# A change to a kernel

A Trainium2 kernel in Tile for eight cores. Each change is traced through the code before it is run; then its result is given, and at the end why.

## The inputs

From the reference program:

~~~python
kernel_name = 'mk_seq_postln_d1_jaxref_r4_19c1e3'
~~~

The reference program's inputs, by name, type and shape, before any split over the cores:

~~~text
L0_attn_x: bfloat16 [4, 1024, 512]
L0_attn_w_qkv: bfloat16 [512, 6144]
L0_attn_w_o: bfloat16 [2048, 512]
L0_ffn_router_w: bfloat16 [32, 512]
L0_ffn_e_bias: bfloat16 [32]
L0_ffn_W_gate: bfloat16 [32, 512, 256]
L0_ffn_W_up: bfloat16 [32, 512, 256]
L0_ffn_W_down: bfloat16 [32, 256, 512]
L0_ffn_shared_gate: bfloat16 [512, 512]
L0_ffn_shared_up: bfloat16 [512, 512]
L0_ffn_shared_down: bfloat16 [512, 512]
~~~

## The kernel

This version passes the check below. Parts that the changes do not touch are left out, as marked.

~~~python
import numpy as np
import ml_dtypes
import concourse.bass as bass
import concourse.tile as tile
from concourse import mybir
_N_CORES = 8
F32 = mybir.dt.float32
BF = mybir.dt.bfloat16
I32 = mybir.dt.int32
U32 = mybir.dt.uint32
ALU = mybir.AluOpType
ACT = mybir.ActivationFunctionType
AX = mybir.AxisListType
GROUPS = [list(range(8))]
ALL8 = ("core_a", "core_b", "hbm")
B, S, D = 4, 1024, 512
# ... lines 17 to 22 stand in the diff
        "L0_ffn_W_gate": (ALL8, None, None),
        "L0_ffn_W_up": (ALL8, None, None),
        "L0_ffn_W_down": (ALL8, None, None),
    }
def _consts():
    bf = ml_dtypes.bfloat16
    c = {}
    c["ident"] = np.eye(128, dtype=np.float32).astype(bf)
    t = np.arange(128)
    c["upper"] = (t[:, None] <= t[None, :]).astype(np.float32).astype(bf)
    pb, pj, pr = t // 32, (t % 32) // 8, t % 8
    blk = pb * 8 + pr
    c["tri"] = ((pj[:, None] == pj[None, :]) & (blk[:, None] < blk[None, :])).astype(np.float32).astype(bf)
    sl = np.arange(640)
    stab = np.where((sl[None, :] // CAP) == pj[:, None], sl[None, :] % CAP, -1)
    c["stab"] = stab.astype(np.float32).astype(bf)
# ... lines 39 to 61 left out
            if r < p:
                ltm[p, :, r] = 1.0
    c["sel"] = sel.reshape(8, 32, 256).astype(bf)
    c["ltm"] = ltm
    return c
def _weave(main, *fills):
    for step, _ in enumerate(main):
        for start, per, g, *end in fills:
            if step >= start and (not end or step < end[0]):
                for _ in range(per):
                    next(g, None)
def _drain(*gens):
    live = list(gens)
    while live:
        for g in list(live):
            try:
# ... lines 78 to 83 stand in the diff
            p = p()
        if p is not None and hasattr(p, "__next__"):
# ... lines 86 to 91 stand in the diff
def kernel(tc: tile.TileContext, ins: dict, outs: list) -> None:
    nc = tc.nc
    out = outs[0]
    x, wqkv, wo = ins["L0_attn_x"], ins["L0_attn_w_qkv"], ins["L0_attn_w_o"]
    rw, eb = ins["L0_ffn_router_w"], ins["L0_ffn_e_bias"]
    wg, wu, wd = ins["L0_ffn_W_gate"], ins["L0_ffn_W_up"], ins["L0_ffn_W_down"]
    sg, su, sd = ins["L0_ffn_shared_gate"], ins["L0_ffn_shared_up"], ins["L0_ffn_shared_down"]
    cst = _consts()
    cd = {k: nc.inline_tensor(np.ascontiguousarray(v), name="cst_" + k) for k, v in cst.items()}
    pid = nc.sync.partition_id()
    pid_act = nc.scalar.partition_id()
    x1_dram = nc.dram_tensor("x1_all", [B * S, D], BF)
    y_dram = [nc.dram_tensor(f"y_all{i}", [E * CAP, D], BF) for i in range(3)]
    from contextlib import ExitStack
    with ExitStack() as st:
        cp = st.enter_context(tc.tile_pool(name="const", bufs=1))
        wp = st.enter_context(tc.tile_pool(name="wts", bufs=1))
        big = st.enter_context(tc.tile_pool(name="big", bufs=1))
        sm = st.enter_context(tc.tile_pool(name="small", bufs=2))
        keep = st.enter_context(tc.tile_pool(name="keep", bufs=1))
        psS = st.enter_context(tc.tile_pool(name="psS", bufs=2, space=bass.MemoryType.PSUM))
        psO = st.enter_context(tc.tile_pool(name="psO", bufs=1, space=bass.MemoryType.PSUM))
        psM = st.enter_context(tc.tile_pool(name="psM", bufs=2, space=bass.MemoryType.PSUM))
        def pipeline(slow):
            def cload(name, shape, dt, src=None):
                t = cp.tile(shape, dt, name="c_" + name)
                nc.sync.dma_start(out=t[:], in_=cd[name][:, :] if src is None else src)
                return t
            ident = cload("ident", [128, 128], BF)
            xn0 = big.tile([128, 8, D], BF, name="xn", tag="xn", bufs=2)
# ... lines 122 to 131 left out
            wv_sb = big.tile([128, 4, 2048], BF, name="wv_sb", tag="wvx", bufs=1)
# ... lines 133 to 139 left out
            rwn = big.tile([32, D], BF, name="rwn", tag="pr", bufs=8)
# ... lines 141 to 161 left out
            def load_router():
                ps = psM.tile([128, 4, 32], BF, name="pm")
                for c in range(4):
                    nc.tensor.transpose(ps[:, c, :], rwn[:, c * 128:(c + 1) * 128], ident[:32, :32])
                nc.vector.tensor_copy(rwT[:], ps[:])
            def load_T(w, name, dst):
                n = big.tile([128, 4, 512], BF, name="wnat", tag="xn", bufs=2)
                nc.sync.dma_start(out=n[:], in_=w.rearrange("(c p) d -> p c d", p=128))
                t = wp.tile([128, 4, 512], BF, name=name)
                dst.append(t)
                yield from _wait(6)
                for dk in range(4):
                    p = psM.tile([128, 512], BF, name="pm")
                    for ik in range(4):
                        nc.tensor.transpose(p[:, ik * 128:(ik + 1) * 128], n[:, ik, dk * 128:(dk + 1) * 128], ident[:])
# ... lines 177 to 179 left out
            def load_experts():
                wgu = big.tile([128, 2, 4, 4, 256], BF, name="wgu", tag="wvx", bufs=1)
# ... lines 182 to 192 left out
            xTs = [big.tile([128, 8, 4, 128], BF, name="xT", bufs=2) for b in range(1)]
            def ev(i):
                return nc.vector.tensor_copy if i % 2 else nc.scalar.copy
            def transpose_x0():
                xT = xTs[0]
                for n in range(8):
                    p = psM.tile([128, 512], BF, name="pm")
                    for c in range(4):
                        nc.tensor.transpose(p[:, c * 128:(c + 1) * 128], xn0[:, n, c * 128:(c + 1) * 128], ident[:])
                    ev(n)(xT[:, n, :, :], p[:].rearrange("p (c t) -> p c t", c=4))
            xoT = keep.tile([128, B, 4, 128], BF, name="xoT")
            def transpose_own():
                for b in range(B):
                    p = psM.tile([128, 512], BF, name="pm")
                    for c in range(4):
                        nc.tensor.transpose(p[:, c * 128:(c + 1) * 128], xown[:, b, c * 128:(c + 1) * 128], ident[:])
                    nc.vector.tensor_copy(xoT[:, b, :, :], p[:].rearrange("p (c t) -> p c t", c=4))
            def gather_xT(b):
                xT = big.tile([128, 8, 4, 128], BF, name="xT", bufs=2)
                xTs.append(xT)
# ... lines 213 to 216 left out
            vT = big.tile([128, B, 2, 8, 128], F32, name="vT", bufs=1)
# ... lines 218 to 220 left out
                    p = psM.tile([128, 512], F32, name="pm")
# ... lines 222 to 227 left out
            def project(b):
                xT = xTs[b]
                qks[b] = {}
                for h in range(2):
                    for s2 in (1, 0):
                        t = qks[b][h, s2] = big.tile([128, S], BF, name="qk", bufs=8)
                        for half in range(2):
                            p = psM.tile([128, 512], F32, name="pm")
# ... lines 236 to 251 left out
            def attend(b):
                c4 = c4s[b] = big.tile([128, 8, 4], BF, name="c4", bufs=2)
                rs = sm.tile([128, 2, 8], F32, name="rsum")
# ... lines 255 to 267 left out
                def recip(h, qt):
                    with nc.allow_low_precision(reason="the reciprocal row sums are matmul operands"):
                        nc.vector.reciprocal(rb[:, h, qt:qt + 1], rs[:, h, qt:qt + 1])
                steps = [(h, qt) for h in range(2) for qt in range(8)]
                LAG = 4
                for i, (h, qt) in enumerate(steps):
                    p = scores(b, h, qt)
                    pr = prs[h, qt] = big.tile([128, S], BF, name="pr", tag="pr", bufs=8)
                    if slow:
# ... lines 277 to 279 left out
                        nc.vector.tensor_scalar(nm[:], m[:], -SCALE_QK, None, op0=ALU.mult)
                        nc.scalar.activation(pr[:], p[:], ACT.Exp, bias=nm[:], scale=SCALE_QK, accum_out=rs[:, h, qt:qt + 1])
                    else:
                        nc.scalar.activation(pr[:], p[:], ACT.Exp, scale=SCALE_QK, accum_out=rs[:, h, qt:qt + 1])
# ... lines 284 to 292 left out
                rsums[b] = rs
            def count_safe(b):
                rs = rsums[b]
                ok = sm.tile([128, 16], F32, name="ok")
                ok2 = sm.tile([128, 16], F32, name="ok2")
                cnt = sm.tile([128, 1], F32, name="okc")
                rf = rs[:].rearrange("p h q -> p (h q)")
                nc.vector.tensor_scalar(ok[:], rf, float(2.0 ** -60), None, op0=ALU.is_ge)
                nc.vector.scalar_tensor_tensor(ok2[:], rf, float(2.0 ** 60), ok[:], op0=ALU.is_le, op1=ALU.mult,
                                               accum_out=cnt[:])
                acc = keep.tile([128, 4], F32, name=f"okacc{b}")
                if b == 0:
                    nc.vector.tensor_copy(acc[:], cnt[:].broadcast_to([128, 4]))
                else:
                    nc.vector.tensor_tensor(acc[:], accs[b - 1][:], cnt[:].broadcast_to([128, 4]), op=ALU.add)
                accs.append(acc)
            def exchange_c(b):
                c4 = c4s[b]
                p = psM.tile([4, 8, 128], BF, name="pm")
                for kt in range(8):
                    nc.tensor.transpose(p[:, kt, :], c4[:, kt, :], ident[:])
# ... lines 314 to 322 left out
            def exchange_flags():
                pf = psM.tile([4, 1], F32, name="pm")
                nc.tensor.matmul(pf[:], accs[3][:], ones1[:], start=True, stop=True)
                fs = sm.tile([4, 8, 8], BF, name="fsend", bufs=1)
                nc.vector.tensor_scalar(fs[:], pf[:].unsqueeze(2).broadcast_to([4, 8, 8]), 2048.0 * B - 0.5, None, op0=ALU.is_lt)
                frecv = sm.tile([4, 8, 8], BF, name="frecv", bufs=1)
                with tc.collective(replica_groups=GROUPS, stream="c", shared_outs=[frecv[:]], sems=1) as cc:
                    (s,) = cc.sems
                    inc = cc.remote_dma_broadcast_einops(frecv[:], fs[:], remote_sem=s, rearrange="R p S f -> S p R f")
                    cc.wait_inc(s, inc, acquire=[frecv[:]])
                return frecv
            def layernorm_stats(t):
                stt = sm.tile([128, 6], F32, name="bnst", bufs=4)
                nc.vector.bn_stats(stt[:], t)
                mv = sm.tile([128, 2], F32, name="bnmv", bufs=4)
                nc.vector.bn_aggr(mv[:], stt[:])
                ve = sm.tile([128, 1], F32, name="bnve", bufs=4)
                nc.vector.tensor_scalar(ve[:], mv[:, 1:2], 1e-5, None, op0=ALU.add)
# ... lines 341 to 361 stand in the diff
                for i in range(5):
                    if i < 4:
                        h, half = i // 2, i % 2
                        p = psM.tile([128, 4, 128], F32, name="pm")
                        nc.tensor.matmul(p[:], hsel[:, h, :], crecv[:, half * 4:(half + 1) * 4, :], start=True, stop=True)
                        nc.vector.tensor_tensor(vc[h][:, half * 4:(half + 1) * 4, :], p[:], vT[:, b, h, half * 4:(half + 1) * 4, :], op=ALU.mult)
                    if i >= 1:
                        h, half = (i - 1) // 2, (i - 1) % 2
# ... lines 370 to 380 stand in the diff
                nc.scalar.activation(x1h[:], t[:], ACT.Identity, bias=nmr[:], scale=rs[:])
                x1 = keep.tile([128, D], F32, name=f"x1s{b}")
# ... lines 383 to 389 stand in the diff
                for c in range(4):
                    nc.tensor.transpose(p[:, 4 + c, :], x1l[:, c * 128:(c + 1) * 128], ident[:])
                exchange_x1(b, dict(x1h=x1h))
                x1T = keep.tile([128, 4, 128], BF, name=f"x1T{b}")
# ... lines 394 to 406 stand in the diff
                sc = sm.tile([128, 32], F32, name="r_sc")
                nc.vector.tensor_tensor(sc[:], sc0[:], ebb[:], op=ALU.add)
                v4 = sc[:].rearrange("p (g c) -> p g c", c=4)
                pr6 = sm.tile([128, 8, 6], F32, name="r_p6", bufs=1)
                nc.vector.tensor_tensor(pr6[:, :, 0:3], v4[:, :, 0:3], v4[:, :, 1:4], op=ALU.add)
                nc.vector.tensor_tensor(pr6[:, :, 3:5], v4[:, :, 0:2], v4[:, :, 2:4], op=ALU.add)
# ... lines 413 to 419 stand in the diff
                nc.vector.max_index(gi[:], g8[:], gs[:])
                g3 = sm.tile([128, 8, 3], F32, name="r_g3", bufs=1)
                nc.vector.tensor_tensor(g3[:], iota32[:, 0:8].unsqueeze(2).broadcast_to([128, 8, 3]),
                                        gi[:, 0:3].unsqueeze(1).broadcast_to([128, 8, 3]), op=ALU.is_equal)
                gm = sm.tile([128, 8], F32, name="r_gm")
                nc.vector.reduce_sum(gm[:], g3[:], axis=AX.X)
# ... lines 426 to 432 stand in the diff
                nc.vector.max_index(mi[:], m8[:], mk[:])
# ... lines 434 to 440 stand in the diff
                cT = sm.tile([32, 128], BF, name="cT")
# ... lines 442 to 448 stand in the diff
                ow = sm.tile([128, 4, 32], F32, name="r_ow", bufs=1)
                nc.vector.tensor_tensor(ow[:], oh[:], sc0[:].unsqueeze(1).broadcast_to([128, 4, 32]), op=ALU.mult)
                w4 = sm.tile([128, 4], F32, name="r_w4")
                nc.vector.reduce_sum(w4[:], ow[:], axis=AX.X)
                wsum = sm.tile([128, 1], F32, name="r_ws")
                nc.vector.reduce_sum(wsum[:], w4[:], axis=AX.X)
                nc.vector.tensor_scalar(wsum[:], wsum[:], 1e-20, None, op0=ALU.add)
                wr = sm.tile([128, 1], F32, name="r_wr")
                nc.vector.reciprocal(wr[:], wsum[:])
# ... lines 458 to 465 stand in the diff
                h = big.tile([128, 4, 128], BF, name="sh_h", tag="pr", bufs=8)
                for ik in range(4):
                    pg = psM.tile([128, 2, 128], F32, name="pm")
                    for c in range(4):
                        nc.tensor.matmul(pg[:, 0, :], sgT[:, c, ik * 128:(ik + 1) * 128], x1T[:, c, :], start=(c == 0), stop=(c == 3))
                    for c in range(4):
                        nc.tensor.matmul(pg[:, 1, :], suT[:, c, ik * 128:(ik + 1) * 128], x1T[:, c, :], start=(c == 0), stop=(c == 3))
                    th = sm.tile([128, 128], F32, name="sh_th", bufs=1)
                    nc.scalar.activation(th[:], pg[:, 0, :], ACT.Tanh, scale=0.5)
# ... lines 475 to 487 stand in the diff
                    (s,) = cc.sems
                    inc = cc.remote_dma_broadcast_einops(call[:], tk["cT"][:], remote_sem=s, repeat="R p f -> S p R f")
                    cc.wait_inc(s, inc, acquire=[call[:]])
                return call
            def exchange_x1(b, tk):
                xv = x1_dram[b * S:(b + 1) * S, :].rearrange("(r p) d -> p r d", p=128)
                with tc.collective(replica_groups=GROUPS, stream="v", shared_outs=[xv], sems=1) as cc:
                    (s,) = cc.sems
                    inc = cc.remote_dma_broadcast_einops(xv, tk["x1h"][:], remote_sem=s, repeat="R p f -> S p R f")
                    cc.wait_inc(s, inc, acquire=[xv])
            def positions(b):
                tk, call = tks[b], calls[b]
                p = psM.tile([128, 128], F32, name="pm")
                for r in range(8):
                    nc.tensor.matmul(p[32 * b:32 * b + 32, :], sel[:, r, :], call[:, r, :], start=(r == 0), stop=(r == 7),
                                     tile_position=(0, 32 * b))
                nc.vector.tensor_copy(dtab[32 * b:32 * b + 32, :], p[32 * b:32 * b + 32, :])
                placed.add(b)
            def rows(b):
                tk, call = tks[b], calls[b]
                cnt = call[:, :, 127]
                tmp = sm.tile([32, 8], F32, name="p_tmp")
                pf = sm.tile([32, 1], F32, name="p_pf")
                tot = sm.tile([32, 1], F32, name="p_tot")
                nc.vector.tensor_tensor(tmp[:], cnt, ltm[:], op=ALU.mult)
                nc.vector.reduce_sum(pf[:], tmp[:], axis=AX.X)
                nc.vector.tensor_tensor(pf[:], pf[:], carry[b][:], op=ALU.add)
                nc.vector.reduce_sum(tot[:], cnt, axis=AX.X)
                nc.vector.tensor_tensor(carry[b + 1][:], tot[:], carry[b][:], op=ALU.add)
# ... lines 517 to 523 stand in the diff
                nc.tensor.matmul(pp[:, 0:32], ones32[:], dg[:], start=False, stop=True)
                compact = b >= 2 and not slow
                if compact:
                    st = sm.tile([32, 1], F32, name="p_st", bufs=1)
# ... lines 528 to 533 stand in the diff
                    nc.vector.tensor_tensor(off[:], pb[:], st[:], op=ALU.subtract)
                    ov = sm.tile([32, 1], F32, name="p_ov", bufs=1)
                    nc.vector.tensor_tensor(ov[:], pb[:], new[:], op=ALU.add)
                    ovb = sm.tile([32, 1], BF, name="p_ovb", bufs=1)
# ... lines 538 to 543 stand in the diff
                    tk["over"] = sm.tile([1, 1], F32, name="p_over")
                    nc.vector.tensor_copy(tk["over"][:], po[:])
                pm = sm.tile([128, 4, 32], F32, name="p_pm", bufs=1)
                nc.vector.tensor_tensor(pm[:], tk["oh"][:], pp[:, 0:32].unsqueeze(1).broadcast_to([128, 4, 32]), op=ALU.mult)
                p4 = sm.tile([128, 4], F32, name="p_p4")
                nc.vector.reduce_sum(p4[:], pm[:], axis=AX.X)
                wv = keep.tile([128, 4], F32, name=f"wv{b}")
                nc.vector.scalar_tensor_tensor(wv[:], p4[:], float(CAP), tk["wk"][:], op0=ALU.is_le, op1=ALU.mult)
                rowf = sm.tile([128, 4], F32, name="p_rowf")
                if compact:
                    ob = sm.tile([128, 32], F32, name="p_ob", bufs=1)
                    nc.vector.tensor_tensor(ob[:], pp[:, 32:64], cbase[:], op=ALU.add)
                    nc.vector.tensor_tensor(pm[:], tk["oh"][:], ob[:].unsqueeze(1).broadcast_to([128, 4, 32]), op=ALU.mult)
                    nc.vector.reduce_sum(rowf[:], pm[:], axis=AX.X)
                    nc.vector.tensor_tensor(rowf[:], rowf[:], p4[:], op=ALU.add)
                else:
                    nc.vector.scalar_tensor_tensor(rowf[:], tk["ei"][:], float(CAP), p4[:], op0=ALU.mult, op1=ALU.add)
                nc.vector.tensor_scalar(rowf[:], rowf[:], -1.0, float(E * CAP - 1), op0=ALU.add, op1=ALU.min)
                row = keep.tile([128, 4], I32, name=f"row{b}")
                nc.vector.tensor_copy(row[:], rowf[:])
                nc.vector.tensor_scalar(row[:], row[:], 0, E * CAP - 1, op0=ALU.max, op1=ALU.min)
                tk["wv"], tk["row"] = wv, row
                yield
            def experts(batches, ydst):
                while batches[-1] not in placed:
                    yield
                lo, hi = 32 * batches[0], 32 * (batches[-1] + 1)
                pe = psM.tile([128, 1], F32, name="pm")
# ... lines 572 to 575 left out
                nc.vector.tensor_tensor(en[lo:hi], ex[lo:hi], dtab[lo:hi, 127:128], op=ALU.add)
                dp = sm.tile([128, 129], BF, name="e_dp")
                nc.vector.tensor_scalar(dp[lo:hi, 0:128], dtab[lo:hi, :], ex[lo:hi], 200.0, op0=ALU.add, op1=ALU.min)
                nc.vector.tensor_copy(dp[lo:hi, 128:129], basec[lo:hi])
                ge = big.tile([128, 640], BF, name="e_ge", tag="pr", bufs=8)
                nc.vector.tensor_scalar(ge[lo:hi], stab[lo:hi], ex[lo:hi], None, op0=ALU.is_ge)
                ohs = big.tile([128, 640], BF, name="e_oh", tag="pr", bufs=8)
                nc.vector.scalar_tensor_tensor(ohs[lo:hi], stab[lo:hi], en[lo:hi], ge[lo:hi], op0=ALU.is_lt, op1=ALU.mult)
                yield
                idx = sm.tile([128, 5], I32, name="e_idx")
                xg = big.tile([128, 5, D], BF, name="xg", tag="xn", bufs=2)
                for i in range(5):
                    pg = psM.tile([128, 132], F32, name="pm")
# ... lines 589 to 591 left out
                    nc.vector.tensor_scalar(le[:], pg[:, 0:128], sval[:, i:i + 1], None, op0=ALU.is_le, op1=ALU.add, accum_out=ct[:])
                    nc.vector.tensor_tensor(idx[:, i:i + 1], ct[:], pg[:, 128:129], op=ALU.add)
# ... lines 594 to 598 left out
                yield from _wait(lat["g"])
                xgT = big.tile([128, 4, 640], BF, name="xgT", tag="xn", bufs=2)
                for i in range(5):
                    yield
                    pt = psM.tile([128, 512], BF, name="pm")
                    for c in range(4):
                        nc.tensor.transpose(pt[:, c * 128:(c + 1) * 128], xg[:, i, c * 128:(c + 1) * 128], ident[:])
                    nc.vector.tensor_copy(xgT[:, :, i * 128:(i + 1) * 128], pt[:].rearrange("p (c t) -> p c t", c=4))
                for j in range(4):
# ... lines 608 to 618 left out
                    th = big.tile([128, 2, CAP], F32, name="e_th", tag="pr", bufs=8)
                    nc.scalar.activation(th[:], pG, ACT.Tanh, scale=0.5)
                    tg = big.tile([128, 2, CAP], F32, name="e_tg", tag="pr", bufs=8)
                    nc.vector.scalar_tensor_tensor(tg[:], th[:], 1.0, pG, op0=ALU.add, op1=ALU.mult)
                    hh = big.tile([128, 2, CAP], BF, name="e_h", tag="pr", bufs=8)
                    nc.vector.scalar_tensor_tensor(hh[:], tg[:], 0.5, pU, op0=ALU.mult, op1=ALU.mult)
                    yield
                    ysb = big.tile([80, 2, D], BF, name="ysb", tag="qk", bufs=8)
                    for c in range(2):
                        py = psM.tile([80, D], F32, name="pm")
                        for it in range(2):
                            nc.tensor.matmul(py[:], hh[:, it, c * 80:(c + 1) * 80], wd_sb[:, j, it, :], start=(it == 0), stop=(it == 1))
                        (nc.scalar.copy if c else nc.vector.tensor_copy)(ysb[:, c, :], py[:])
                    yield
                    yv = ydst[:, :].rearrange("(r j c p) d -> j p r c d", r=8, j=4, p=80)[j]
                    with tc.collective(replica_groups=GROUPS, stream="y", shared_outs=[yv], sems=1) as cc:
# ... lines 635 to 645 stand in the diff
                en = sm.tile([128, 1], F32, name="e_en")
                nc.vector.tensor_tensor(en[lo:hi], pe[lo:hi], dtab[lo:hi, 127:128], op=ALU.add)
                ex = sm.tile([128, 1], F32, name="e_ex")
# ... lines 649 to 655 stand in the diff
                nc.vector.tensor_copy(cs[lo:hi], pc[lo:hi])
                ce = sm.tile([128, 1], F32, name="e_ce", bufs=1)
                nc.vector.tensor_tensor(ce[lo:hi], pc[lo:hi], ln[lo:hi], op=ALU.add)
                ge = sm.tile([128, 128], BF, name="e_ge1", bufs=1)
                nc.vector.tensor_scalar(ge[lo:hi], iota128[lo:hi], cs[lo:hi], None, op0=ALU.is_ge)
                oh = sm.tile([128, 128], BF, name="e_oh1", bufs=1)
                nc.vector.scalar_tensor_tensor(oh[lo:hi], iota128[lo:hi], ce[lo:hi], ge[lo:hi], op0=ALU.is_lt, op1=ALU.mult)
# ... lines 663 to 670 stand in the diff
                ct = sm.tile([128, 1], F32, name="e_ct")
                nc.vector.tensor_scalar(le[:], pg[:, 0:128], pidx[:], None, op0=ALU.is_le, op1=ALU.add, accum_out=ct[:])
                idx = sm.tile([128, 1], I32, name="e_idx1", bufs=1)
                nc.vector.tensor_tensor(idx[:], ct[:], pg[:, 128:129], op=ALU.add)
                nc.vector.tensor_scalar(idx[:], idx[:], 0, B * S - 1, op0=ALU.max, op1=ALU.min)
# ... lines 676 to 692 stand in the diff
                    for it in range(2):
                        nc.tensor.matmul(py[:], hs[j][:, it, :], wd_sb[:, j, it, :], start=(j == 0 and it == 0), stop=(j == 3 and it == 1))
                for j in range(4):
                    p = psS.tile([128, 2, 4, 128], F32, name="S")
                    for u in range(2):
                        w = (wg_sb, wu_sb)[u]
                        for it in range(2):
                            for c in range(4):
                                nc.tensor.matmul(p[:, u, it, :], w[:, j, c, it * 128:(it + 1) * 128], xgT[:, c, :], start=(c == 0), stop=(c == 3))
                    if j > 0:
                        down(j - 1)
                    th = big.tile([128, 2, 128], F32, name="e_th", tag="pr", bufs=8)
                    nc.scalar.activation(th[:], p[:, 0, 0:2, :], ACT.Tanh, scale=0.5)
                    tg = big.tile([128, 2, 128], F32, name="e_tg", tag="pr", bufs=8)
                    nc.vector.scalar_tensor_tensor(tg[:], th[:], 1.0, p[:, 0, 0:2, :], op0=ALU.add, op1=ALU.mult)
                    nc.vector.scalar_tensor_tensor(tg[:], tg[:], 0.5, p[:, 1, 0:2, :], op0=ALU.mult, op1=ALU.mult)
# ... lines 709 to 715 stand in the diff
                yv = ydst[0:1024, :].rearrange("(r p) d -> p r d", r=8)
                with tc.collective(replica_groups=GROUPS, stream="y", shared_outs=[yv], sems=1) as cc:
# ... lines 718 to 745 stand in the diff
                with tc.collective(replica_groups=GROUPS, stream="o", shared_outs=[every[:]], sems=1) as cc:
                    (s,) = cc.sems
                    inc = cc.remote_dma_broadcast_einops(every[:], y[:], remote_sem=s, repeat="R p f -> S p R f")
                    cc.wait_inc(s, inc, acquire=[every[:]])
# ... lines 750 to 756 stand in the diff
            def adv(g, n=1):
                for _ in range(n):
                    next(g, None)
            with tc.manual_schedule(engines=eng):
                transpose_x0()
                p0 = project(0)
                adv(p0, 8)
                transpose_own()
                gather_xT(1)
                pv, p1 = project_v(), project(1)
                _weave(attend(0), (0, 2, p0), (4, 1, pv), (8, 1, pv), (8, 1, p1))
                _drain(pv, p1)
                exq = lambda b: _seq(_wait(1), lambda: exchange_c(b), lambda: count_safe(b))
                load_router()
                gather_xT(2)
                wg_sb, wu_sb = load_experts()
                p2, e0, t0 = project(2), exq(0), tokens(0)
                _weave(attend(1), (0, 1, p2), (0, 1, e0), (3, 2, t0, 7), (7, 1, t0), (15, 1, _seq(lambda: positions(0))))
                _drain(p2, t0)
                gather_xT(3)
                p3, e1, t1 = project(3), exq(1), tokens(1)
                lt = _seq(load_T(sg, "sgT", shT), load_T(su, "suT", shT), load_T(sd, "sdT", shT))
                full = _seq(lambda: positions(1), lambda: experts([0, 1], y_dram[0]))
                _weave(attend(2), (0, 1, p3), (0, 1, e1), (3, 2, t1, 7), (7, 1, t1), (0, 1, lt), (9, 1, rows(0)), (15, 2, full))
                _drain(p3, lt, t1)
                e2, t2 = exq(2), tokens(2)
                sh0, r1 = shared(0), rows(1)
                _weave(attend(3), (0, 1, e2), (0, 2, full), (3, 2, t2, 7), (7, 1, t2), (8, 1, r1))
# ... lines 785 to 791 stand in the diff
                    _drain(t2)
                    _drain(r1)
                    _drain(rest)
                    _drain(chain)
                    _drain(sh0)
                    _drain(sh1)
# ... lines 798 to 826 stand in the diff
                    if "over" in tks[b]:
                        nc.vector.tensor_tensor(fl[:], fl[:], tks[b]["over"][:], op=ALU.add)
                flag = sm.tile([1, 1], I32, name="flag")
                nc.vector.tensor_copy(flag[:], fl[:])
            return flag
        flag = pipeline(False)
        unsafe = nc.values_load(flag[0:1, 0:1], min_val=0, max_val=128)
        with tc.If(unsafe > 0):
            pipeline(True)
~~~

## The check

Each version is built for the chip and then run in the instruction-level simulator with its race detector on. The run must end, and the outputs must be finite and agree with the reference within bounds. A version can fail by a data race, a semaphore race, a deadlock, NaN or inf, wrong values, a read of memory that it has not written, or a refusal by the build. The simulator fills memory that was never written with NaN and refuses most reads of bytes that still belong to an earlier tile. Tile gives a tile its slot at its first write; tiles of one tag take their slots in the order in which the code first writes them, while other ready work may be reordered; a deadlock over slots is found when the kernel is built.

## Change 1, to the kernel above

~~~diff
--- before.py
+++ after.py
@@ -17,6 +17,10 @@
 NH, DH = 16, 128
 E, K, I = 32, 4, 256
 CAP = 160
+RS_S = 0.703952253
+RS_A = 2.38924456
+RS_B = 3.0 / RS_S ** 2
+RS_C = 0.5 * RS_S ** 3
 SCALE_QK = 1.0 / float(np.sqrt(np.float32(DH)))
 def input_shard_spec():
     return {
@@ -78,6 +82,22 @@
                 next(g)
             except StopIteration:
                 live.remove(g)
+def _sched(clk, *gens):
+    ready = [clk[0]] * len(gens)
+    live = list(range(len(gens)))
+    while live:
+        i = next((i for i in live if ready[i] <= clk[0] + 1e-6), None)
+        if i is None:
+            clk[0] = min(ready[i] for i in live)
+            continue
+        try:
+            r = next(gens[i])
+        except StopIteration:
+            live.remove(i)
+            continue
+        busy, delay = r if r is not None else (0.5, 0.9)
+        ready[i] = clk[0] + max(busy, delay)
+        clk[0] += busy
 def _seq(*parts):
     for p in parts:
         if callable(p):
@@ -86,6 +106,9 @@
             yield from p
         else:
             yield
+def _until(cond):
+    while not cond():
+        yield 0.0, 0.5
 def _wait(n):
     for _ in range(n):
         yield
@@ -341,21 +364,20 @@
                 y = sm.tile([128, 1], F32, name="bny", bufs=4)
                 sh = sm.tile([128, 1], I32, name="bnsh", bufs=4)
                 nc.vector.tensor_scalar(sh[:], ve[:].bitcast(I32), 1, None, op0=ALU.logical_shift_right)
-                nc.vector.tensor_scalar(y[:].bitcast(I32), sh[:], -1.0, float(0x5F3759DF), op0=ALU.mult, op1=ALU.add)
-                for c in (3.0, 12.0, 768.0):
+                nc.vector.tensor_scalar(y[:].bitcast(I32), sh[:], -1.0, float(0x5F1FFFF9), op0=ALU.mult, op1=ALU.add)
+                for c in (RS_A, RS_B):
                     z = sm.tile([128, 1], F32, name="bnz", bufs=4)
                     nc.vector.scalar_tensor_tensor(z[:], y[:], ve[:], y[:], op0=ALU.mult, op1=ALU.mult)
                     y2 = sm.tile([128, 1], F32, name="bny", bufs=4)
                     nc.vector.scalar_tensor_tensor(y2[:], z[:], c, y[:], op0=ALU.subtract, op1=ALU.mult)
                     y = y2
-                    if c < 700.0:
-                        yield
                 rs = sm.tile([128, 1], F32, name="bnrs", bufs=4)
-                nc.vector.tensor_scalar(rs[:], y[:], -1.0 / 8192.0, None, op0=ALU.mult)
+                nc.vector.tensor_scalar(rs[:], y[:], RS_C, None, op0=ALU.mult)
+                yield 0.1, 3.3
                 return mv, rs
             def tokens(b):
                 while b not in crs:
-                    yield
+                    yield 0.0, 0.5
                 crecv = crs[b]
                 vc = [big.tile([128, 8, 128], BF, name="vc", tag="pr", bufs=8) for _ in range(2)]
                 pa = psO.tile([128, 512], F32, name="pa")
@@ -370,11 +392,10 @@
                         for r in range(half * 4, half * 4 + 4):
                             nc.tensor.matmul(pa[:], vc[h][:, r, :], wo_sb[:, 2 * r + h, :],
                                              start=(i == 1 and r == 0), stop=(i == 4 and r == 7))
-                    yield
+                    yield (0.4, 1.1) if i == 0 else (1.6, 1.6) if i < 4 else (1.2, 1.2)
                 t = sm.tile([128, D], F32, name="tsum", bufs=1)
                 nc.vector.tensor_tensor(t[:], pa[:], xown[:, b, :], op=ALU.add)
                 mv, rs = yield from layernorm_stats(t[:])
-                yield from _wait(lat["ln"])
                 nmr = sm.tile([128, 1], F32, name="x1nmr", bufs=1)
                 nc.vector.scalar_tensor_tensor(nmr[:], mv[:, 0:1], -1.0, rs[:], op0=ALU.mult, op1=ALU.mult)
                 x1h = sm.tile([128, D], BF, name="x1h")
@@ -383,7 +404,7 @@
                 nc.vector.tensor_scalar(x1[:], t[:], mv[:, 0:1], rs[:], op0=ALU.subtract, op1=ALU.mult)
                 x1l = sm.tile([128, D], BF, name="x1l", bufs=1)
                 nc.vector.tensor_tensor(x1l[:], x1[:], x1h[:], op=ALU.subtract)
-                yield from _wait(lat["l2"])
+                yield 0.1, 1.7
                 p = psM.tile([128, 8, 128], BF, name="pm")
                 for c in range(4):
                     nc.tensor.transpose(p[:, c, :], x1h[:, c * 128:(c + 1) * 128], ident[:])
@@ -394,13 +415,13 @@
                 nc.vector.tensor_copy(x1T[:], p[:, 0:4, :])
                 x1lT = sm.tile([128, 4, 128], BF, name="x1lT", bufs=1)
                 nc.scalar.copy(x1lT[:], p[:, 4:8, :])
-                yield from _wait(1)
+                yield 0.8, 1.5
                 pl = psM.tile([128, 32], F32, name="pm")
                 for c in range(8):
                     nc.tensor.matmul(pl[:], (x1T if c < 4 else x1lT)[:, c % 4, :], rwT[:, c % 4, :], start=(c == 0), stop=(c == 7))
-                yield
                 ex = sm.tile([128, 32], F32, name="r_ex")
                 nc.scalar.activation(ex[:], pl[:], ACT.Exp, scale=-1.0)
+                yield 0.4, 0.9
                 nc.vector.tensor_scalar(ex[:], ex[:], 1.0, None, op0=ALU.add)
                 sc0 = sm.tile([128, 32], F32, name="r_sc0")
                 nc.vector.reciprocal(sc0[:], ex[:])
@@ -413,7 +434,7 @@
                 nc.vector.tensor_tensor(pr6[:, :, 5], v4[:, :, 0], v4[:, :, 3], op=ALU.add)
                 gs = sm.tile([128, 8], F32, name="r_gs")
                 nc.vector.reduce_max(gs[:], pr6[:], axis=AX.X)
-                yield
+                yield 0.1, 1.8
                 g8 = sm.tile([128, 8], F32, name="r_g8")
                 gi = sm.tile([128, 8], U32, name="r_gi")
                 nc.vector.max(g8[:], gs[:])
@@ -426,7 +447,7 @@
                 mk = sm.tile([128, 32], F32, name="r_mk")
                 nc.vector.tensor_tensor(mk[:].rearrange("p (g c) -> p g c", c=4), sc[:].rearrange("p (g c) -> p g c", c=4),
                                         gm[:].unsqueeze(2).broadcast_to([128, 8, 4]), op=ALU.mult)
-                yield
+                yield 0.1, 1.0
                 m8 = sm.tile([128, 8], F32, name="r_m8")
                 mi = sm.tile([128, 8], U32, name="r_mi")
                 nc.vector.max(m8[:], mk[:])
@@ -434,7 +455,7 @@
                 oh = keep.tile([128, 4, 32], BF, name=f"oh{b}")
                 nc.vector.tensor_tensor(oh[:], iota32[:].unsqueeze(1).broadcast_to([128, 4, 32]),
                                         mi[:, 0:4].unsqueeze(2).broadcast_to([128, 4, 32]), op=ALU.is_equal)
-                yield from _wait(lat["r"])
+                yield 0.1, 0.8
                 pc = psM.tile([32, 128], F32, name="pm")
                 for k in range(4):
                     nc.tensor.matmul(pc[:], oh[:, k, :], upper[:], start=(k == 0), stop=(k == 3))
@@ -442,7 +463,7 @@
                 nc.vector.tensor_copy(cT[:], pc[:])
                 tk = tks[b] = dict(x1h=x1h, cT=cT, oh=oh, x1s=x1, x1T=x1T)
                 calls[b] = exchange_tok(b, tk)
-                yield
+                yield 0.3, 0.4
                 ei = keep.tile([128, 4], F32, name=f"ei{b}")
                 nc.vector.tensor_copy(ei[:], mi[:, 0:4])
                 tk["ei"] = ei
@@ -458,8 +479,10 @@
                 wk = keep.tile([128, 4], F32, name=f"wk{b}")
                 nc.vector.tensor_scalar(wk[:], w4[:], wr[:], 2.5, op0=ALU.mult, op1=ALU.mult)
                 tk["wk"] = wk
-                yield
+                yield 0.1, 2.4
             def shared(b):
+                while b not in tks:
+                    yield 0.0, 0.5
                 tk = tks[b]
                 sgT, suT, sdT = shT
                 x1T = tk["x1T"]
@@ -475,13 +498,14 @@
                     tg = sm.tile([128, 128], F32, name="sh_tg", bufs=1)
                     nc.vector.scalar_tensor_tensor(tg[:], th[:], 1.0, pg[:, 0, :], op0=ALU.add, op1=ALU.mult)
                     nc.vector.scalar_tensor_tensor(h[:, ik, :], tg[:], 0.5, pg[:, 1, :], op0=ALU.mult, op1=ALU.mult)
-                    yield
-                yield
+                    yield 0.7, 0.8
+                yield 0.0, 0.6
                 pd = psM.tile([128, 512], F32, name="pm")
                 for ik in range(4):
                     nc.tensor.matmul(pd[:], h[:, ik, :], sdT[:, ik, :], start=(ik == 0), stop=(ik == 3))
                 nc.vector.tensor_tensor(tk["x1s"][:], pd[:], tk["x1s"][:], op=ALU.add)
-                yield
+                shd.add(b)
+                yield 1.1, 1.8
             def exchange_tok(b, tk):
                 call = big.tile([32, 8, 128], BF, name="call", bufs=2)
                 with tc.collective(replica_groups=GROUPS, stream="t", shared_outs=[call[:]], sems=1) as cc:
@@ -517,7 +541,7 @@
                 nc.vector.tensor_scalar(pf[:], pf[:], 200.0, None, op0=ALU.min)
                 dg = sm.tile([32, 32], BF, name="p_dg")
                 nc.vector.tensor_scalar(dg[:], ident[:32, :32], pf[:], None, op0=ALU.mult)
-                yield
+                yield 0.1, 1.8
                 pp = psM.tile([128, 64], F32, name="pm")
                 for k in range(4):
                     nc.tensor.matmul(pp[:, 0:32], upper[:], tk["oh"][:, k, :], start=(k == 0), stop=False)
@@ -528,6 +552,7 @@
                     nc.vector.tensor_scalar(st[:], carry[b][:], float(CAP), None, op0=ALU.min)
                     new = sm.tile([32, 1], BF, name="p_new", bufs=1)
                     nc.vector.scalar_tensor_tensor(new[:], carry[b + 1][:], float(CAP), st[:], op0=ALU.min, op1=ALU.subtract)
+                    yield 0.2, 0.8
                     pb = psM.tile([32, 1], F32, name="pm")
                     nc.tensor.matmul(pb[:], slte[:], new[:], start=True, stop=True)
                     off = sm.tile([32, 1], F32, name="p_off", bufs=1)
@@ -538,6 +563,7 @@
                     nc.vector.tensor_scalar(ovb[:], ov[:], 128.5, None, op0=ALU.is_gt)
                     dg2 = sm.tile([32, 32], BF, name="p_dg2", bufs=1)
                     nc.vector.tensor_scalar(dg2[:], ident[:32, :32], off[:], None, op0=ALU.mult)
+                    yield 0.1, 1.4
                     nc.tensor.matmul(pp[:, 32:64], ones32[:], dg2[:], start=True, stop=True)
                     po = psM.tile([1, 1], F32, name="pm")
                     nc.tensor.matmul(po[:], ovb[:], ones32[:, 0:1], start=True, stop=True)
@@ -635,11 +661,11 @@
                         (s,) = cc.sems
                         inc = cc.remote_dma_broadcast_einops(yv, ysb[:], remote_sem=s, repeat="R p c f -> S p R c f")
                         cc.wait_inc(s, inc, acquire=[yv])
-                ready.add(id(ydst))
+                ready[id(ydst)] = clk[0] + 6.0
                 yield
             def experts_last(b, ydst):
                 while b not in placed:
-                    yield
+                    yield 0.0, 0.5
                 lo, hi = 32 * b, 32 * b + 32
                 pe = psM.tile([128, 1], F32, name="pm")
                 nc.tensor.matmul(pe[:hi, :], tri[:hi, :hi], dtab[:hi, 127:128], start=True, stop=True)
@@ -649,7 +675,7 @@
                 nc.vector.tensor_scalar(ex[lo:hi], pe[lo:hi], float(CAP), None, op0=ALU.min)
                 ln = sm.tile([128, 1], BF, name="e_ln", bufs=1)
                 nc.vector.scalar_tensor_tensor(ln[lo:hi], en[lo:hi], float(CAP), ex[lo:hi], op0=ALU.min, op1=ALU.subtract)
-                yield
+                yield 0.1, 1.0
                 pc = psM.tile([128, 1], F32, name="pm")
                 nc.tensor.matmul(pc[:], slt[lo:hi, :], ln[lo:hi, :], start=True, stop=True)
                 cs = sm.tile([128, 1], F32, name="e_cs", bufs=1)
@@ -663,8 +689,7 @@
                 dp = sm.tile([128, 129], BF, name="e_dp")
                 nc.vector.tensor_scalar(dp[lo:hi, 0:128], dtab[lo:hi, :], cs[lo:hi], 255.0, op0=ALU.add, op1=ALU.min)
                 nc.vector.tensor_copy(dp[lo:hi, 128:129], basec[lo:hi])
-                yield
-                yield
+                yield 0.1, 1.5
                 pg = psM.tile([128, 132], F32, name="pm")
                 nc.tensor.matmul(pg[:, 0:129], oh[lo:hi, :], dp[lo:hi, :], start=True, stop=True)
                 le = sm.tile([128, 128], F32, name="e_le", bufs=1)
@@ -676,17 +701,19 @@
                 xg = big.tile([128, D], BF, name="xg1", tag="pr", bufs=8)
                 nc.gpsimd.indirect_dma_start(out=xg[:], out_offset=None, in_=x1_dram[:, :],
                                              in_offset=bass.IndirectOffsetOnAxis(ap=idx[:, 0:1], axis=0))
+                yield 0.2, 0.2
                 pk = psM.tile([128, 4, 128], F32, name="pm")
                 for j in range(4):
                     nc.tensor.matmul(pk[:, j, :], jrow[lo:hi, j, :], oh[lo:hi, :], start=True, stop=True)
                 mask = sm.tile([128, 4, 128], BF, name="e_mask", bufs=1)
                 nc.scalar.copy(mask[:], pk[:])
-                yield from _wait(lat["g"])
+                yield 0.3, 3.0
                 pt = psM.tile([128, 512], BF, name="pm")
                 for c in range(4):
                     nc.tensor.transpose(pt[:, c * 128:(c + 1) * 128], xg[:, c * 128:(c + 1) * 128], ident[:])
                 xgT = big.tile([128, 4, 128], BF, name="xgT1", tag="pr", bufs=8)
                 nc.vector.tensor_copy(xgT[:], pt[:].rearrange("p (c t) -> p c t", c=4))
+                yield 0.5, 0.9
                 py = psO.tile([128, D], F32, name="cps")
                 hs = []
                 def down(j):
@@ -709,7 +736,8 @@
                     hh = big.tile([128, 2, 128], BF, name="e_h", tag="pr", bufs=8)
                     nc.vector.tensor_tensor(hh[:], tg[:], mask[:, j, :].unsqueeze(1).broadcast_to([128, 2, 128]), op=ALU.mult)
                     hs.append(hh)
-                    yield
+                    yield (1.1, 1.1) if j == 0 else (1.5, 1.5)
+                yield 0.0, 0.9
                 down(3)
                 ysb = sm.tile([128, D], BF, name="ysb1", bufs=1)
                 nc.vector.tensor_copy(ysb[:], py[:])
@@ -718,28 +746,30 @@
                     (s,) = cc.sems
                     inc = cc.remote_dma_broadcast_einops(yv, ysb[:], remote_sem=s, repeat="R p f -> S p R f")
                     cc.wait_inc(s, inc, acquire=[yv])
-                ready.add(id(ydst))
-                yield
+                ready[id(ydst)] = clk[0] + 5.0
+                yield 0.4, 0.4
             def finish(b, ysrc):
-                while id(ysrc) not in ready:
-                    yield
+                while not (id(ysrc) in ready and (slow or ready[id(ysrc)] <= clk[0]) and "row" in tks[b]):
+                    yield 0.0, 0.5
                 tk = tks[b]
                 ygs = []
+                dw = big.tile([128, 4, 128], BF, name="dw", tag="pr", bufs=8)
                 for k in range(4):
                     yg = big.tile([128, D], BF, name="yg", tag="qk", bufs=8)
                     nc.gpsimd.indirect_dma_start(out=yg[:], out_offset=None, in_=ysrc[:, :],
                                                  in_offset=bass.IndirectOffsetOnAxis(ap=tk["row"][:, k:k + 1], axis=0))
                     ygs.append(yg)
-                yield from _wait(lat["g"])
+                    nc.vector.tensor_scalar(dw[:, k], ident[:], tk["wv"][:, k:k + 1], None, op0=ALU.mult)
+                yield 0.1, 4.0
+                while b not in shd:
+                    yield 0.0, 0.5
                 pa = psM.tile([128, D], F32, name="pm")
                 for k in range(4):
-                    dw = sm.tile([128, 128], BF, name="dw", bufs=4)
-                    nc.vector.tensor_scalar(dw[:], ident[:], tk["wv"][:, k:k + 1], None, op0=ALU.mult)
-                    nc.tensor.matmul(pa[:], dw[:], ygs[k][:], start=(k == 0), stop=(k == 3))
+                    nc.tensor.matmul(pa[:], dw[:, k], ygs[k][:], start=(k == 0), stop=(k == 3))
                 t2 = big.tile([128, D], F32, name="tsum2", tag="pr", bufs=8)
                 nc.vector.tensor_tensor(t2[:], pa[:], tk["x1s"][:], op=ALU.add)
+                yield 1.2, 1.8
                 mv, rs = yield from layernorm_stats(t2[:])
-                yield
                 y = big.tile([128, D], BF, name="yfin", tag="pr", bufs=8)
                 nc.vector.tensor_scalar(y[:], t2[:], mv[:, 0:1], rs[:], op0=ALU.subtract, op1=ALU.mult)
                 every = big.tile([128, 8, D], BF, name="every", tag="xT", bufs=2)
@@ -750,7 +780,7 @@
                 nc.sync.dma_start(out=out[b].rearrange("(r p) d -> p r d", p=128), in_=every[:])
             lat = dict(ln=1, l2=1, g=2, r=1)
             tks, crs, calls, shT = {}, {}, {}, []
-            placed, ready = set(), set()
+            placed, ready, shd, clk = set(), {}, set(), [0.0]
             eng = {mybir.EngineType.PE, mybir.EngineType.Activation, mybir.EngineType.DVE, mybir.EngineType.Pool}
             def new_slots(b, ydst):
                 return experts([b], ydst) if slow else experts_last(b, ydst)
@@ -785,7 +815,13 @@
                 exchange_c(3)
                 rest = _seq(t2, lambda: positions(2), lambda: new_slots(2, y_dram[1]))
                 chain = _seq(tokens(3), lambda: positions(3), lambda: new_slots(3, y_dram[2]))
-                sh1, sh2, sh3, r2 = shared(1), shared(2), shared(3), rows(2)
+                def late_rows():
+                    while "row" not in tks[2] or 3 not in placed:
+                        yield 0.0, 0.5
+                    yield from rows(3)
+                r3 = late_rows()
+                sh1, sh2, sh3 = shared(1), shared(2), shared(3)
+                r2 = _seq(_until(lambda: 2 in placed), lambda: rows(2))
                 f0, f1, f2, f3 = [finish(b, y_dram[max(0, b - 1)]) for b in range(B)]
                 if slow:
                     _drain(full)
@@ -798,29 +834,16 @@
                     count_safe(3)
                     frecv = exchange_flags()
                 else:
-                    fill = _seq(full, rest, r2, sh0, sh1, sh2, f0, f1, f2)
-                    adv(fill, 4)
-                    adv(chain, 5)
-                    for n in (2, 2, 2, 2, 1, 2, 2, 2, 2, 2, 1):
-                        adv(chain)
-                        adv(fill, n)
-                    _drain(r2)
-                    r3 = rows(3)
-                    for n in (1, 1, 1, 1, 1):
-                        adv(chain)
-                        adv(fill, n)
-                    adv(r3, 5)
-                    for n in (1, 1, 1, 1):
-                        adv(chain)
-                        adv(fill, n)
-                    count_safe(3)
-                    frecv = exchange_flags()
-                    _drain(full, chain, fill)
+                    flags = []
+                    def safe():
+                        yield 0.0, 20.0
+                        count_safe(3)
+                        flags.append(exchange_flags())
+                    _sched(clk, chain, full, rest, _seq(sh0, sh1, sh2, sh3), f0, f1, r2, f2, r3, f3, safe())
+                    frecv = flags[0]
                 if slow:
-                    for g in (f0, f1, sh2, r2, f2, rows(3)):
+                    for g in (f0, f1, sh2, r2, f2, r3, sh3, f3):
                         _drain(g)
-                _drain(sh3)
-                _drain(f3)
                 fl = sm.tile([1, 1], F32, name="fl")
                 nc.vector.reduce_sum(fl[:], frecv[0:1, :, 0], axis=AX.X)
                 for b in range(2, B):
~~~

### Trace

1. Hunks in order.
 - Constants `RS_S`, `RS_A`, `RS_B`, `RS_C`.
 - New build-time scheduler `_sched`, plus `_until`.
 - `layernorm_stats`: magic number, two iterations instead of three, final scale `RS_C`, one yield.
 - `tokens`: yields become (busy, delay) pairs; some move.
 - `shared`: waits for `tks`, adds to `shd`.
 - `rows`: two new yields inside `compact`, with PSUM tile `pp` live.
 - `experts` and `experts_last`: `ready` becomes a dict of times; yields move.
 - `finish`: new guards; `dw` moves from pool `sm` to `big` tag "pr", [128,4,128], written before the gather wait.
 - Tail: fixed `adv` lists replaced by `_sched` over eleven generators; slow drain list extended with `r3`, `sh3`, `f3`.

2. Does the shorter iteration give 1/sqrt? Let Y1 = S·y0·(A − x·y0²). The first trip gives y1 = (x·y0² − A)·y0 = −Y1/S. The second gives z = x·Y1²/S², and (z − 3/S²)·y1 = (3 − x·Y1²)·Y1/S³. Multiplying by 0.5·S³ leaves 0.5·Y1·(3 − x·Y1²), one exact Newton step with positive sign. The magic 0x5F1FFFF9 rounds in fp32 to 0x5F200000, a shift of 7 units in the last place of the seed, negligible. These constants leave roughly 7e-4 after one step, so about 1e-6 after the second. The numbers hold.

3. Can `_sched` spin for ever? A poll yields `0.0, 0.5`, so its ready time moves ahead; when nobody is ready `clk[0]` jumps to the minimum. Bare yields map to (0.5, 0.9). Each guard needs a setter: `placed` by `positions`, `"row"` by `rows`, `shd` by `shared`, `ready` by the experts. r2 needs 2 placed (rest); r3 needs row 2 and 3 placed (chain); f3 needs y_dram[2], row 3 and shd 3. No cycle.

4. Can `tks[2]` be missing when `late_rows` evaluates `"row" not in tks[2]`? During attend(3), `(3, 2, t2, 7)` gives 8 advances and `(7, 1, t2)` one per step. tokens(2) yields 5 in the loop, 1 in the stats, then 1.7, x1lT, ex, gs, mk, oh: 12. The 13th advance sets `tks[2]`, at step 11 of at least 16 steps. The key exists. In `finish`, `tks[b]` is looked up only after `id(ysrc) in ready`, which follows its tokens. The same count puts `tks[0]` and `tks[1]` before positions at step 15.

5. Could experts_last(2) and experts_last(3) interleave? They share bufs=1 tags: "cps", `e_mask`, `e_oh1`. PE writing batch 3's `py` between two `down` calls of batch 2 would deadlock. By hand, taking full as finished:
 - chain i=0 ends at 0.4; rest places 2 by 0.9; sh takes 0.7; chain i=1..4 runs 1.6 to 7.6; stats, ready 10.9.
 - rest first segment 7.7, second 9.3, gather 10.8, mask 11.1, xgT 14.5.
 - f0 gathers 8.5, f1 gathers 10.1, r2 starts 10.2.
 - rest j=0 at 16.1, j=1 17.3, j=2 18.8, j=3 20.4, down(3) near 23.
 - chain exchanges counts at about 22.7, then owes 2.4 more and positions(3).
 Batch 3's first `experts_last` tile comes after about 26, past batch 2's `ysb1` copy. Any leftover segments of full would cost 0.5 each and also delay chain; some lines of `experts` are left out, so its exact remainder is not countable, but the margin is about 3.

6. Do the new yields in `rows` exhaust psM "pm" (2 slots)? `pp` stays live over two yields, leaving one slot. Inside rows, `pb` is read by `off` and `ov` before the second yield, and `po` is taken after. Other segments: tokens' `p` and `pl` are read before their yields (the yield between `pl` and its Exp was removed); `pg` and `pd` in shared, `pa` in finish, `pe`, `pc`, `pg`, `pk`, `pt` in experts_last are all evacuated before yielding. r3 starts only after row 2, so two `pp` are never live together. One slot always cycles.

7. Does `start=True` on `pp[:, 32:64]` spoil columns 0:32? The Trainium skill's PSUM page says first_mm clears bits over the bank, not data. The 0:32 group has ended with `stop=True`, so its sums remain.

8. "pr", 8 slots, each at least 2048 bytes (`[128, S]` BF); `dw` takes 1024. Peak in a rest segment: xgT1, previous hh, th, tg, new hh. The previous hh is consumed by `down(j-1)` before th is written, so 4 live. Add sh_h 1 and one each (dw or t2) for f0, f1 and, late, f2: 8 at most. Early, vc (2), sh_h and experts' tiles are fewer. In finish, `dw` is read by matmuls before t2 is written. It fits, without much room.

9. "qk", 8 slots: each finish holds 4 `yg`. f0 and f1 overlap from 10.1 to 12.5: exactly 8, with full's `ysb` tiles already past because f0 requires `ready`. f2 starts after about 28, when f0 has long consumed its tiles. f3 starts only after batch 3's send, near 45, past f1. Fits.

10. "bnmv" and "bnrs" have 4 slots held over the stats yield. tokens(3) uses its pair by 11.1; afterwards at most f0 to f3 hold one each. "bny" tiles no longer live across a yield.

11. Operands: `dw[:, k]` is a [128,128] SBUF write by VectorE with fp32 pointer scalar `wv`; `wv` is written in rows with `row`, which the guard requires. "call" slot for batch 3 reuses batch 1's, whose last reader rows(1) ran in attend(3).

12. Slow path: pairs are ignored by `_drain`. The list f0, f1, sh2, r2, f2, r3, sh3, f3 meets every guard in order, since sh0, sh1, rest and chain are drained first and `slow or` skips the clock. `safe` delivers `flags[0]` after count_safe(2) ran in e2; both branches set `frecv`.

13. Collectives keep one order on every core, since the build-time clock does not depend on the core. Gathers of `ysrc` follow the send and its `wait_inc` in code order.

14. Weighing: no certain fault. The riskiest part is interleaved slot use, "cps"/`e_mask` and the 8 "pr" slots; the hand schedule keeps batch 2 ahead of batch 3, and `late_rows` serialises `pp`. A slot deadlock is the residual risk. The forecast is a pass.

Verdict before the run: it passes the check (chance of passing: 83 in 100).

### Result

The version passed the check.

## Why change 1 passed

A near version deadlocked:

~~~text
concourse.bass_interp.DeadlockException: Deadlock detected!
Tile pm_3022 (needed by I-3023, InstMatmult from kernel.py::680) is waiting for a slot of tag 'pm' (without tag= or offset=, a tile's tag is its name) of pool 'psM' (bufs=2); all of that tag's slots are held by pm_2974, pm_3017.
If the tiles on a line above must be live at the same time, raise bufs= for their tag or give some of them another tag.
Core 0, ins I-3025, InstTensorCopy from kernel.py::682 deadlocked waiting for instruction I-3023, InstMatmult from kernel.py::680 to complete in instruction I-3025
[cut]
~~~

From that version to this one:

~~~diff
--- before.py
+++ after.py
@@ -420,7 +420,7 @@
                 for c in range(8):
                     nc.tensor.matmul(pl[:], (x1T if c < 4 else x1lT)[:, c % 4, :], rwT[:, c % 4, :], start=(c == 0), stop=(c == 7))
-                yield 0.4, 0.6
                 ex = sm.tile([128, 32], F32, name="r_ex")
                 nc.scalar.activation(ex[:], pl[:], ACT.Exp, scale=-1.0)
+                yield 0.4, 0.9
                 nc.vector.tensor_scalar(ex[:], ex[:], 1.0, None, op0=ALU.add)
                 sc0 = sm.tile([128, 32], F32, name="r_sc0")
@@ -767,7 +767,7 @@
                 for k in range(4):
                     nc.tensor.matmul(pa[:], dw[:, k], ygs[k][:], start=(k == 0), stop=(k == 3))
-                yield 1.2, 1.2
                 t2 = big.tile([128, D], F32, name="tsum2", tag="pr", bufs=8)
                 nc.vector.tensor_tensor(t2[:], pa[:], tk["x1s"][:], op=ALU.add)
+                yield 1.2, 1.8
                 mv, rs = yield from layernorm_stats(t2[:])
                 y = big.tile([128, D], BF, name="yfin", tag="pr", bufs=8)
~~~

The resource that the near version ran out of is tag "pm" in psM: two slots shared by every generator that `_sched` interleaves. `rows` keeps `pp` across `yield 0.2, 0.8` and `yield 0.1, 1.4`, so while it is live another "pm" tile left unread at its generator's yield takes the last slot. In `tokens`, the `ex` activation reads `pl` before `yield 0.4, 0.9`. In `finish`, the `t2` add reads `pa` before `yield 1.2, 1.8`. `late_rows` keeps the two compact `pp` tiles apart.

The near version yielded between those matmuls and their readers. Its waiting tile pm_3022 is `pc` of `experts_last`: by the hunk headers, and as the near version has the same line numbers there, 680 and 682 are its matmul and the `cs` copy. Holder pm_3017 fits only a `pa` of `finish`: the ids leave room for four instructions, 3018 to 3021, before pm_3022, and of the "pm" tiles unread at a yield only `pa` has exactly four matmuls before it (`pl` has eight, `pp` five and more). The message does not say whose tile pm_2974 is: `pp` or another `pa` fits; `pl` looks less likely.

The `cs` copy, I-3025, waits for I-3023. The `t2` add that frees `pa` is written later on VectorE, whose queue the Trainium skill's PSUM page calls strict FIFO. `tc.manual_schedule` lists VectorE here, so the add stays behind the `cs` copy in the written order, and the slot never comes back. The rule comes from the message (two slots, both held) and the code order.

In the earlier kernel `pl` also crossed a yield, but `pp` and `pa` did not, and the fixed `adv` counts set the order.

On a chip. No chip run of this version is shown, and a pass in the simulator leaves that open.

The trace in hindsight. The forecast was right. Step 6 decided it: it saw `pp` held over two yields with one slot left, noted that the yield between `pl` and its Exp was gone, and listed `pa` among the tiles read before yielding. The pass settles the doubts over "pr", "qk" and the batch order of "cps" for this build. Step 5's times rest on full being finished and on left-out lines of `experts`; the numbers near 26 and 45 are estimates. Step 4 takes the step count of `attend` and the setting of `crs` from left-out lines. Step 14 put the main risk at "cps" and the "pr" slots, while the near version broke on "pm".

To carry over. When generators sharing a two-slot PSUM tag are re-interleaved by a build-time scheduler, list every tile of that tag that is still unread at a yield. If the tiles that can be held together fill the slots, and `tc.manual_schedule` fixes the engines' order as here, the next one written deadlocks when the read that would free one stands behind work that waits for it.
